# A change to a kernel

A Trainium2 kernel in raw Bass. Each change is traced through the code before it is run; then its result is given, and at the end why.

## The inputs

From the reference program:

~~~python
kernel_name = 'mk_macaron_d2_jaxref_r8_3e36d1'
~~~

The reference program's inputs, by name, type and shape:

~~~text
L0_attn_x: float32 [8, 256, 128]
L0_attn_Wqkv: float32 [384, 128]
L0_attn_Wout: float32 [128, 128]
L0_attn_bout: float32 [128]
L0_ffn_gate_w: float32 [128, 8]
L0_ffn_w1: float32 [8, 128, 512]
L0_ffn_w2: float32 [8, 512, 128]
L1_attn_W_q: float32 [128, 128]
L1_attn_b_q: float32 [128]
L1_attn_W_k: float32 [128, 128]
L1_attn_b_k: float32 [128]
L1_attn_W_v: float32 [128, 128]
L1_attn_b_v: float32 [128]
L1_attn_W_o: float32 [128, 128]
L1_attn_b_o: float32 [128]
L1_attn_rel_k_table: float32 [5, 8]
L1_attn_rel_v_table: float32 [5, 8]
L1_ffn_gate_W: float32 [8, 128]
L1_ffn_w1_e: float32 [8, 128, 512]
L1_ffn_w3_e: float32 [8, 128, 512]
L1_ffn_w2_e: float32 [8, 512, 128]
L1_ffn_w1_s: float32 [8, 128, 64]
L1_ffn_w3_s: float32 [8, 128, 64]
L1_ffn_w2_s: float32 [8, 64, 128]
~~~

## The kernel

This version passes the check below. Parts that the changes do not touch are left out, as marked.

~~~python
from contextlib import ExitStack
import numpy as np
import concourse.bass as bass
from concourse import mybir
FP32 = mybir.dt.float32
BF16 = mybir.dt.bfloat16
FP32R = mybir.dt.float32r
I32 = mybir.dt.int32
U32 = mybir.dt.uint32
ALU = mybir.AluOpType
ACT = mybir.ActivationFunctionType
AX = mybir.AxisListType
P = 128
B, S, D = 8, 256, 128
TPB = S // P
T = B * TPB
E = 8
F = 512
FT = F // P
NE = E + 1
# ... lines 21 to 32 stand in the diff
ROUNDS_0 = (range(0, 1), range(1, 2))
# ... lines 34 to 37 left out
CAP = 2 * S // E
# ... lines 39 to 42 left out
class Net:
    def __init__(self, nc, ctx):
        self.nc, self.ctx = nc, ctx
        self.x = self.sb("x_tokens", [P, T, D])
        self.xnT = self.sb("normed_T", [P, T * P])
        self.xn = self.sb("normed_pair", [P, TPB, D])
# ... lines 49 to 51 left out
        self.rstd = self.sb("ln_rstd", [P, T])
        self.minus_half = self.sb("minus_half", [P, T])
        self.ident = self.sb("ident", [P, P])
# ... lines 55 to 57 left out
        self.bank = [self.scores[:, n // 2, n % 2, :] for n in range(4)] + [b[:, :] for b in later]
        self.bankb = [b.bitcast(BF16) for b in self.bank]
        self.logit = self.sb("router_logit", [P, T, E])
        self.prob = self.sb("router_prob", [P, T, E])
# ... lines 62 to 76 left out
        views, at = {}, 0
        for name, (rows, columns, dt) in layout.items():
# ... lines 79 to 83 left out
    def shared(self, name):
# ... lines 85 to 87 left out
    def sb(self, name, shape, dt=FP32):
        return self.ctx.enter_context(self.nc.sbuf_tensor(name, shape, dt))
# ... lines 90 to 93 left out
    def sem(self, name):
        return self.ctx.enter_context(self.nc.semaphore(name))
class Landed:
    def __init__(self, net, name, many):
        self.sem, self.base = net.shared(name)
        net.counts[name] = self.base + 16 * many
    def at(self, n):
        return self.base + 16 * n
class Chain:
    def __init__(self, eng, sem, base=0):
        self.eng, self.sem, self.base, self.n = eng, sem, base, 0
# ... lines 105 to 110 left out
class Tally:
    def __init__(self, net, name, per, turns=B):
        self.sem, self.base = net.shared(name)
        self.new = self.base == 0
        self.per = per
        net.counts[name] = self.base + turns * per
    def prime(self, eng):
        if self.new:
            eng.sem_inc(self.sem, 1)
    def at(self, n, k):
        return n * self.per + (self.base + k + 1)
class Spread:
    def __init__(self, net, name):
        self.net = net
        self.first = net.ready is None
        groups = T // GROUP
        (self.own, self.own_at), (self.var_ready, self.var_at), (self.rstd_ready, self.rstd_at) = (
            net.shared(s) for s in ("norm_stats_steps", "norm_var_ready", "norm_rstd_ready"))
        for s, many in (("norm_stats_steps", 2 * groups), ("norm_var_ready", groups), ("norm_rstd_ready", groups)):
            net.counts[s] = net.counts.get(s, 0) + many
    def vector(self, dve, g):
        net, v = self.net, self.net.nc.vector
        tiles = range(g * GROUP, (g + 1) * GROUP)
        if self.first:
            dve.wait_ge(net.xload[g], 16)
        for t in tiles:
            ins = v.bn_stats(net.stats[:, t, :], net.x[:, t, :])
        ins.then_inc(self.own, 1)
        dve.wait_ge(self.own, self.own_at + 2 * g + 1)
        for t in tiles:
            ins = v.bn_aggr(net.mv[:, t, :], net.stats[:, t, :])
        ins.then_inc(self.own, 1)
        dve.wait_ge(self.own, self.own_at + 2 * g + 2)
        at = slice(g * GROUP, (g + 1) * GROUP)
        v.tensor_scalar_add(net.vareps[:, at], net.mv[:, at, 1], EPS).then_inc(self.var_ready, 1)
    def gpsimd(self, pool, groups=range(T // GROUP)):
        net = self.net
        for g in groups:
            pool.wait_ge(self.var_ready, self.var_at + g + 1)
            at = slice(g * GROUP, (g + 1) * GROUP)
            net.nc.gpsimd.tensor_tensor(net.rstd[:, at], net.vareps[:, at], net.minus_half[:, at],
                                        ALU.pow).then_inc(self.rstd_ready, 1)
# ... lines 153 to 161 stand in the diff
        self.xnT = Tally(net, "front_xnT", groups, 1)
# ... lines 163 to 190 stand in the diff
        v.tensor_tensor(net.logit[:, :, :], lg, net.rmax[:, :].unsqueeze(2).to_broadcast([P, T, E]),
                        ALU.subtract).then_inc(self.logit.sem, 1)
        dve.wait_ge(self.exps.sem, self.exps.at(0, 1))
        chain.then_wait(v.reduce_sum(net.rsum[:, :], net.prob[:, :, :], AX.X))
# ... lines 195 to 231 stand in the diff
                                       net.rstd[:, at], ALU.subtract, ALU.mult)
class ExpertChoice:
    def __init__(self, net, name, gate_w, w1, w2, loaded, weights=None, attention=None):
        self.net, self.gate_w, self.w1, self.w2, self.weights = net, gate_w, w1, w2, weights
        self.before = net.ready
        self.loaded = loaded
# ... lines 238 to 240 left out
        self.xn = Tally(net, "choice_xn", 2, HALVES)
        self.xnT_psum = Tally(net, "choice_xnT_psum", 2, HALVES)
        self.xnT = Tally(net, "choice_xnT", 2, HALVES)
        self.logits = Tally(net, "choice_logits", 1, HALVES)
        self.logit = Tally(net, "choice_logit", 1, HALVES)
        self.exps = Tally(net, "choice_exps", 1, HALVES)
        self.router_steps = Tally(net, "choice_router_steps", 5 + 1 + 2 * (CAP // 8) + 4, HALVES)
        self.probT_psum = Tally(net, "choice_probT_psum", 1, HALVES)
        self.picked = Tally(net, "choice_picked", 1, HALVES)
# ... lines 250 to 255 stand in the diff
        self.gathered = Tally(net, "choice_gathered", 2, pairs)
        self.xgT = Tally(net, "choice_xgT", 2, pairs)
        self.bcast = Tally(net, "choice_bcast", E // 2, pairs)
        self.spread = Tally(net, "choice_spread", E // 2, pairs)
# ... lines 260 to 265 left out
        self.added = Tally(net, "choice_added", 2, pairs)
        net.ready = (self.added.sem, self.added.at(pairs, 0))
# ... lines 268 to 271 left out
    def bank_of(self, h, k=0):
        return self.net.bank[4 + k if h == 0 else 7]
# ... lines 274 to 284 left out
        net, v, at = self.net, self.net.nc.vector, self.tiles_of(h)
# ... lines 286 to 292 left out
        net, v, at, chain = self.net, self.net.nc.vector, self.tiles_of(h), self.chains[h]
# ... lines 294 to 301 left out
        net, v = self.net, self.net.nc.vector
# ... lines 303 to 305 left out
        net, v, chain = self.net, self.net.nc.vector, self.chains[h]
# ... lines 307 to 311 left out
        net, v, chain = self.net, self.net.nc.vector, self.chains[h]
# ... lines 313 to 320 left out
        net, v, at = self.net, self.net.nc.vector, self.tiles_of(h)
# ... lines 322 to 327 left out
    def vector(self, dve):
        net, v = self.net, self.net.nc.vector
# ... lines 330 to 359 left out
        def spread(i, e):
# ... lines 361 to 399 left out
        def experts(i, more):
            for e in range(E + 2):
# ... lines 402 to 405 left out
                if i == 0:
# ... lines 407 to 412 stand in the diff
                if self.weights and not more and 1 <= e <= E:
                    self.weights.make_lower(dve, v, 0, e - 1)
            dve.wait_ge(self.summed.sem, self.summed.at(i, E))
            v.tensor_copy(net.accb[:, :, :], net.acc[:, :, :]).then_inc(self.added.sem, 1)
            dve.wait_ge(self.added.sem, self.added.at(i, 1))
# ... lines 418 to 421 left out
    def split_rows(self, pool, i):
        net, g = self.net, self.net.nc.gpsimd
        pool.wait_ge(self.gathered.sem, self.gathered.at(i, 0))
        for q in range(4):
            step = 3 * q
# ... lines 427 to 435 left out
    def gpsimd(self, pool):
        self.split_rows(pool, 0)
        self.group_front(pool, 1, 0)
        self.group_front(pool, 1, 1)
        self.split_rows(pool, 1)
    def later_pairs(self, pool):
# ... lines 442 to 449 stand in the diff
        self.net.nc.scalar.copy(self.net.half_xnT[h][:, k * width:(k + 1) * width], self.bank_of(h, k)
                                ).then_inc(self.xnT.sem, 1)
    def exponentials(self, act, h):
        at = self.tiles_of(h)
        act.wait_ge(self.logit.sem, self.logit.at(h, 1))
        self.net.nc.scalar.activation(self.net.prob[:, at, :], self.net.logit[:, at, :], ACT.Exp
                                      ).then_inc(self.exps.sem, 1)
    def scalar(self, act):
        net, nc = self.net, self.net.nc
# ... lines 459 to 478 left out
        def experts(i, more):
            for e in range(E + 1):
# ... lines 481 to 484 left out
                if i == 0 and 3 <= e < 5:
# ... lines 486 to 494 stand in the diff
                        self.weights.round_upper(1, e - 1)
# ... lines 496 to 499 left out
        net = self.net
# ... lines 501 to 508 left out
        net = self.net
# ... lines 510 to 516 left out
        net = self.net
# ... lines 518 to 524 left out
        net = self.net
# ... lines 526 to 531 left out
    def tensor(self, pe):
        net, nc, mm = self.net, self.net.nc, self.net.nc.tensor.matmul
# ... lines 534 to 583 left out
        def combine(i, e):
# ... lines 585 to 587 left out
            for tt in range(TPB):
                for b in range(2):
                    rows = slice(CAP * b, CAP * (b + 1))
# ... lines 591 to 593 left out
        def experts(i, more):
            for e in range(E + 2):
# ... lines 596 to 603 left out
                if e >= 2:
# ... lines 605 to 610 stand in the diff
                    self.turn_probabilities(pe, 1)
# ... lines 612 to 614 left out
def choice_buffers(net):
# ... lines 616 to 619 left out
    net.shared_upper = net.late_rounded[:, net.choice_at + CHOICE_WORDS - 2 * F:]
    net.rowsels = v["row_selectors"].rearrange("r (i m) -> r i m", i=2)
    net.posTb = [v["pick_number_T_bf16"][:, h * S:(h + 1) * S] for h in range(HALVES)]
    net.posT = v["pick_number_T"]
    front = net.kv2[:, :, :, :, :].rearrange("p a b c d -> p (a b c d)"), net.xnT
    net.half_normed = [f[:, 0:HALF * D].rearrange("p (t d) -> p t d", t=HALF) for f in front]
    net.half_xnT = [f[:, HALF * D:2 * HALF * D] for f in front]
    net.probT, net.leftT, net.gateT = v["prob_T"], v["left_T"], v["gate_T"]
    net.pos = v["pick_number"].rearrange("p (t e) -> p t e", e=E)
    net.y = v["pick_results"].rearrange("p (a d) -> p a d", a=2)
    net.xnq = net.prod2[:, :, :, :].rearrange("p a b d -> p (a b) d")
    net.pick = net.xnT_upper.rearrange("p (q e k) -> p q e k", q=4, e=E)
    parts = net.xnT_lower[:, 0:2 * 4 * D].rearrange("p (i q d) -> p i q d", i=2, q=4)
    net.xnq_upper, net.xnq_lower = parts[:, 0], parts[:, 1]
    third = net.choice_at // 3
    net.back = net.late[:, third:2 * third].rearrange("p (a k) -> p a k", a=4)
    net.xgT = net.late[:, 2 * third:3 * third].rearrange("p (e b k) -> p e b k", e=E, b=2)
    net.numbers = net.sb("numbers_row", [P, CAP])
    net.number_col = net.sb("numbers_column", [P, 1])
    net.choice_steps = net.sem("choice_constants_steps")
    net.choice_const = net.sem("choice_constants_ready")
# ... lines 641 to 653 left out
        ins = g.affine_select(out=part, in_=part, compare_op=ALU.is_equal, fill=0.0, base=-2 * E * i,
                              pattern=[[-1, E], [-E, 2], [0, CAP]], channel_multiplier=1)
# ... lines 656 to 660 left out
    at = T * D
    net.normed_rows = v["normed"].rearrange("p (t d) -> p t d", t=T)
    net.back_rows = net.late[:, 0:T * TOP * D].rearrange("p (t k d) -> p t k d", t=T, k=TOP)
    after = T * D + 2 * 2 * P
    net.block_rows = net.late[:, after:after + FETCHED * D].rearrange("p (s d) -> p s d", s=FETCHED)
    net.block_T = net.late_rounded[:, at:at + 4 * P].rearrange("p (i s k) -> p i s k", i=2, s=2)
    net.at_row = v["at_row"].rearrange("p (s k) -> p s k", s=RING)
    net.in_block = v["in_block"].rearrange("p (c i b) -> p c i b", c=T * TOP, i=2)
    net.which_block = net.xnT[:, 0:T * TOP * BLOCKS].rearrange("p (c b) -> p c b", c=T * TOP)
    net.results = net.xnT[:, 0:SLOTS * D].rearrange("p (s d) -> p s d", s=SLOTS)
    net.hidden = net.hid[:, 0].rearrange("p (s f) k -> p s (f k)", s=2)
    net.hiddenT = net.hid[:, 1].rearrange("p (s f) k -> p s f k", s=2)
    net.place = net.sb("row_places", [P, T, TOP], U32)
    small = net.v[:, :, :, :].rearrange("p a b d -> p (a b d)")
    net.choice_gate = small[:, 0:32].rearrange("p (t k) -> p t k", k=TOP)
    net.choice_block = small[:, 32:64].rearrange("p (t k) -> p t k", k=TOP)
    net.choice_row = small[:, 64:96].rearrange("p (t k) -> p t k", k=TOP)
    net.choice_parts = small[:, 96:160].bitcast(U32).rearrange("p (i t k) -> p i t k", i=2, k=TOP)
    net.sorted = small[:, 160:160 + 2 * BLOCKS].rearrange("p (i b) -> p i b", i=2)
    net.source = small[:, 240:240 + BLOCKS].bitcast(U32)
# ... lines 681 to 710 left out
class WeightSplit:
    def __init__(self, net, whole, lower, uppers, loaded):
        self.net, self.whole, self.lower_parts, self.uppers, self.loaded = net, whole, lower, uppers, loaded
        self.upper_made = [net.sem(f"weights_{w}_upper") for w in (1, 3)]
        self.lower_made = net.sem("weights_lower_parts")
    def upper(self, w, e):
        routed, shared = self.uppers
        return routed[w][:, e, :] if e < E else shared[:, w * F:(w + 1) * F]
# ... lines 719 to 738 stand in the diff
        self.placed = Tally(net, "tokens_placed", 1, 1)
        self.at_row = Tally(net, "tokens_at_row", T * TOP // RING, 1)
        self.moved = Tally(net, "tokens_moved", T * TOP, 1)
# ... lines 742 to 758 left out
        net.ready = (self.added.sem, self.added.at(1, 0))
    def group_done(self, g):
        return self.added.sem, self.added.at(0, (3, 5, 7, 8)[g])
    def sync(self, sp):
        net = self.net
# ... lines 764 to 771 stand in the diff
        for g, landed in enumerate(self.back):
            at = slice(g * GROUP, (g + 1) * GROUP)
            sp.dma_start(net.back_rows[:, at, :, :].rearrange("p t k d -> p t (k d)"), results[:, at, :]
                         ).then_inc(landed.sem, 16)
    def vector(self, dve):
        net, v = self.net, self.net.nc.vector
        if self.before:
            dve.wait_ge(*self.before)
        else:
            dve.wait_ge(net.const, 4)
        for t in (self.front.xn, self.front.lower, self.front.logit, self.router_steps, self.selected, self.placed,
# ... lines 783 to 792 stand in the diff
            dve.wait_ge(self.turned.sem, self.turned.at(0, max(i - 1, 0)))
            v.tensor_tensor(net.hidden[:, i % 2, :], net.sil[:, i % 2, :], net.bank[2 + i % 2],
                            ALU.mult).then_inc(self.gated.sem, 1)
# ... lines 796 to 799 left out
        def out(i):
# ... lines 801 to 807 left out
            slot, turn = n % SLOTS, n // SLOTS
# ... lines 809 to 812 left out
        def step(i):
            if i + 1 < len(self.units):
                gated(i + 1)
            ahead = i + 2 - self.first_block
            if 0 <= ahead < BLOCKS:
                rows_lower(ahead)
            if i >= 1:
                out(i - 1)
        def at_rows(r):
            if r:
                dve.wait_ge(self.moved.sem, self.moved.at(0, r * RING))
# ... lines 824 to 838 stand in the diff
            at = slice(g * GROUP, (g + 1) * GROUP)
            dve.wait_ge(self.back[g].sem, self.back[g].at(1))
            v.tensor_tensor(net.back_rows[:, at, 0, :], net.back_rows[:, at, 0, :], net.back_rows[:, at, 1, :],
                            ALU.add).then_inc(self.added.sem, 1)
# ... lines 843 to 845 left out
    def add_back(self, dve, g, steps):
        net, at = self.net, slice(g * GROUP, (g + 1) * GROUP)
        dve.wait_ge(self.out.sem, self.out.at(1, 0))
# ... lines 849 to 855 stand in the diff
        by_expert = [t.rearrange("p (e t) -> p e t", e=E) for t in temp]
# ... lines 857 to 869 stand in the diff
        chain(v.tensor_tensor(net.gate[:, :, :], net.left[:, :, :], net.prob[:, :, :], ALU.mult))
# ... lines 871 to 878 left out
        chain.then_wait(v.tensor_tensor(by_expert[0], by_expert[1], by_expert[0], ALU.subtract))
        chain.then_wait(v.reduce_sum(net.blocks[:, :], by_expert[2], AX.X))
        chain.then_wait(v.tensor_tensor_scan(net.block_end[:, :], net.blocks[:, :], net.blocks[:, :], 0.0, ALU.add,
                                             ALU.max))
# ... lines 883 to 889 stand in the diff
        later, both = net.rmax, net.rsum
        chain(v.reduce_max(later[:, :], by_tile[1], AX.X))
        chain.then_wait(v.reduce_sum(both[:, :], by_tile[1], AX.X))
        chain(v.tensor_tensor(net.place[:, :, 0], both[:, :], later[:, :], ALU.subtract))
        chain.then_wait(v.tensor_copy(net.place[:, :, 1], later[:, :]))
        chain(v.tensor_scalar(net.choice_parts[:, 0], net.place[:, :, :], 7, None, ALU.logical_shift_right))
# ... lines 896 to 901 stand in the diff
        chain(v.reduce_sum(net.choice_gate[:, :, 1], by_tile[2], AX.X))
        chain.then_wait(v.tensor_tensor(by_tile[3], net.gate[:, :, :], by_tile[2], ALU.subtract))
        chain(v.reduce_sum(net.choice_gate[:, :, 0], by_tile[3], AX.X))
        every = [P, T * TOP, BLOCKS]
# ... lines 906 to 911 stand in the diff
    def block_experts(self, dve, chain):
        net, v = self.net, self.net.nc.vector
        after = net.accb[0:1, :, :].rearrange("p a d -> p (a d)")[:, 0:BLOCKS * E].rearrange("p (n e) -> p n e", e=E)
        chain.then_wait(v.tensor_tensor(after, net.block_numbers[0:1, :].unsqueeze(2).to_broadcast([1, BLOCKS, E]),
                                        net.block_end[0:1, :].unsqueeze(1).to_broadcast([1, BLOCKS, E]), ALU.is_ge))
        number = net.acc[0:1, 0, 0:BLOCKS]
        chain.then_wait(v.reduce_sum(number, after, AX.X))
        v.tensor_scalar(net.expert_of[:, :], number, float(E - 1), float(F), ALU.min,
                        ALU.mult).then_inc(self.experts.sem, 1)
    def block_sources(self, dve, chain):
# ... lines 922 to 929 left out
        v.tensor_scalar(net.source[:, :], net.source[:, :], 1, None,
                        ALU.logical_shift_right).then_inc(self.indexed.sem, 1)
    def gpsimd(self, pool):
        net, g = self.net, self.net.nc.gpsimd
        self.front.spread.gpsimd(pool)
        def fetch(b):
            slot = b % FETCHED
            if b >= FETCHED:
                pool.wait_ge(self.rowsT.sem, self.rowsT.at(0, b - FETCHED + 1))
            source = bass.IndirectOffsetOnAxis(ap=net.source[:, b:b + 1], axis=0)
            g.indirect_dma_start(net.block_rows[:, slot, :], None, self.token_rows, source
                                 ).then_inc(self.fetched[slot].sem, 16)
        for landed in self.stored:
            pool.wait_ge(landed.sem, landed.at(1))
        pool.wait_ge(self.indexed.sem, self.indexed.at(0, 1))
        for b in range(FETCHED):
            fetch(b)
        for b in range(BLOCKS):
            slot = b % SLOTS
            pool.wait_ge(self.out.sem, self.out.at(0, self.first_block + b + 1))
            target = bass.IndirectOffsetOnAxis(ap=net.target[:, b:b + 1], axis=0)
            g.indirect_dma_start(self.result_rows, target, net.results[:, slot, :], None,
                                 bounds_check=T * P * TOP - 1, oob_is_err=False).then_inc(self.returned[slot].sem, 16)
            if b + FETCHED < BLOCKS:
                fetch(b + FETCHED)
    def scalar(self, act):
# ... lines 956 to 966 stand in the diff
# ... lines 967 to 972 left out
        def rows_upper(b):
            act.wait_ge(self.rowsT.sem, self.rowsT.at(0, b + 1))
            if b >= 2:
                act.wait_ge(self.up.sem, self.up.at(0, 2 * (self.first_block + b - 2) + 2))
            nc.scalar.copy(net.block_T[:, 0, b % 2, :], net.bank[7][:, 0:P]).then_inc(self.rows_upper.sem, 1)
        silu(0)
        for i in range(len(self.units) + 1):
            if i >= 1:
# ... lines 981 to 986 stand in the diff
    def tensor(self, pe):
        net, nc, mm = self.net, self.net.nc, self.net.nc.tensor.matmul
        if not self.before:
            pe.wait_ge(net.const, 4)
# ... lines 991 to 997 stand in the diff
# ... lines 998 to 1004 left out
        def halves(w, i):
# ... lines 1006 to 1009 left out
            return (self.weights.uppers[0][w].rearrange("p e f -> p (e f)")[:, at],
                    self.weights.lower_parts[w][:, :, :].rearrange("p e f -> p (e f)")[:, at])
        def up(i):
# ... lines 1013 to 1019 stand in the diff
                high, low = net.block_T[:, 0, n % 2, :], net.block_T[:, 1, n % 2, :]
            for w in range(2):
                bank = net.bank[2 * w + i % 2]
                upper, lower = halves(w, i)
# ... lines 1024 to 1044 left out
        def down(i):
# ... lines 1046 to 1048 left out
            for f in range(FT):
                if kind == "shared":
                    w2 = self.w2[:, E, f, :]
                else:
                    w2 = self.w2[:, :, :, :].rearrange("p e f d -> p (e f d)")[:, bass.ds(expert[i] + f * D, D)]
# ... lines 1054 to 1056 left out
        def move(c):
# ... lines 1058 to 1061 left out
            mm(net.bank[7][:, 3 * P:3 * P + 2 * BLOCKS], net.at_row[:, c % RING, :],
               net.in_block[:, c, :, :].rearrange("p i b -> p (i b)"), start=(c == 0),
               stop=(c == T * TOP - 1)).then_inc(self.moved.sem, 1)
        up(0)
# ... lines 1066 to 1071 stand in the diff
                turn_rows(ahead)
            if i >= 1:
# ... lines 1074 to 1083 stand in the diff
MASKED = slice(51, 58)
# ... lines 1085 to 1087 left out
class Attention:
    def __init__(self, net, name, rel, w):
# ... lines 1090 to 1143 left out
    def vector(self, dve):
# ... lines 1145 to 1154 left out
        def normalise(n):
            dve.wait_ge(self.xnT_psum.sem, self.xnT_psum.at(n, 0))
            for tt in range(TPB):
                t = n * TPB + tt
                at = slice(t, t + 1) if isinstance(t, int) else bass.ds(t, 1)
                ins = v.tensor_scalar(net.xn[:, tt, :], net.x[:, at, :].rearrange("p a d -> p (a d)"),
                                      net.mv[:, at, 0], net.rstd[:, at], ALU.subtract, ALU.mult)
            ins.then_inc(self.xn.sem, 1)
# ... lines 1163 to 1174 left out
        def split(n, b, chain, between=lambda: None, then=lambda: None):
# ... lines 1176 to 1354 left out
    def gpsimd(self, pool):
        net, g = self.net, self.net.nc.gpsimd
        self.biased.prime(pool)
        self.spread.gpsimd(pool)
        pool.wait_ge(*self.w["loaded"])
        for n in range(B):
            if self.follow and n == B - 1:
                self.follow.group_front(pool, 0, 0)
            xt = net.x[:, n * TPB:(n + 1) * TPB, :]
            pool.wait_ge(self.xn.sem, self.xn.at(n, 1))
            g.tensor_tensor(xt, xt, self.w["bias"].unsqueeze(1).to_broadcast([P, TPB, D]),
                            ALU.add).then_inc(self.biased.sem, 1)
        if self.follow:
            self.follow.group_front(pool, 0, 1)
            pool.wait_ge(self.stacks.sem, self.stacks.at(B - 1, 1))
# ... lines 1370 to 1390 left out
        def exponentials(n):
            for i in range(len(self.units)):
                act.wait_ge(self.b_scored.sem, self.b_scored.at(n, i + 1))
                act.wait_ge(self.pv.sem, self.pv.at(n, max(i - 1, 0)))
                nc.scalar.activation(net.pT[:, i % 2, :, :], net.scores[:, 1], ACT.Exp).then_inc(self.exps.sem, 1)
                if i == self.units_first:
                    by_head(n, 0)
                if self.follow and n == B - 2 and i < 2:
                    self.follow.copy_group(act, 0, i)
            by_head(n, 1)
# ... lines 1401 to 1410 left out
        def step(n, b, with_max, with_front):
            special(n, b)
            if self.follow and n == B - 1:
                self.follow.exponentials(act, 0)
            shifted_queries(n)
            if not (isinstance(n, int) and n == 0):
                turned(n - 1)
            if with_front:
                normed(n + 2)
            exponentials(n)
            if with_front:
                stacked(n + 2, b, range(4))
            if not with_max:
                turned(n)
# ... lines 1425 to 1684 left out
def build(nc, x, l0_qkv, l0_out, l0_bout, l1_q, l1_k, l1_v, l1_bq, l1_bk, l1_bv, l1_out, l1_bout, rel_k, rel_v,
          l0_gate, l0_w1, l0_w2, l1_gate, l1_w1, l1_w3, l1_w2, l1_s1, l1_s3, l1_s2, out, stages=range(6)):
    with ExitStack() as ctx:
# ... lines 1688 to 1691 left out
        l1_gate_sb = net.sb("l1_gate_w", [P, E])
        l1_w1_sb, w1_lower = net.sb_twice("l1_w1", [P, NE, F])
        l1_w3_sb, w3_lower = net.sb_twice("l1_w3", [P, NE, F])
        l1_w2_sb = net.sb("l1_w2", [P, NE, FT, D])
# ... lines 1696 to 1712 left out
        causal = dict(qkv=net.wqkv1[:, :], out=l1_wout[:, :], bias=l1_bias[:, :], loaded=(att_loaded, 4 * 16),
                      mask=((slice(P - 1, P), net.causal[:, 0, P - 1:P]), (slice(0, P), net.causal[:, 1, :])),
                      maskT=((slice(0, 1), net.causal[:, 2, 0:1]), (slice(0, P), net.causal[:, 3, :])))
        made = []
        weights = WeightSplit(net, (l1_w1_sb, l1_w3_sb), (w1_lower, w3_lower), l1_upper, (l1_loaded, 6 * 16))
# ... lines 1718 to 1732 stand in the diff
        def _(sp):
            for g, loaded in enumerate(net.xload):
                at = slice(g * GROUP, (g + 1) * GROUP)
                sp.dma_start(net.x[:, at, :], x.rearrange("b (a p) d -> p (b a) d", p=P)[:, at, :]).then_inc(loaded, 16)
# ... lines 1737 to 1812 left out
def kernel(**inputs):
# ... lines 1814 to 1817 left out
    for name in _INS:
# ... lines 1819 to 1821 left out
        args.append(nc.dram_tensor(f"in_{name}", a.shape, mybir.dt.from_np(a.dtype), kind="ExternalInput").ap())
# ... lines 1823 to 1826 left out
~~~

## The check

Each version is built for the chip and then run in the instruction-level simulator with its race detector on. The run must end, and the outputs must be finite and agree with the reference within bounds. A version can fail by a data race, a semaphore race, a deadlock, NaN or inf, wrong values, a read of memory that it has not written, or a refusal by the build. The simulator fills memory that was never written with NaN and refuses most reads of bytes that still belong to an earlier tile.

## Change 1, to the kernel above

~~~diff
--- before.py
+++ after.py
@@ -21,12 +21,13 @@
 SHARED = 0.5 * 0.5 / 8
 GROUP = 4
 TOP = 2
-LEAD = 11
 RING = 8
 BLOCKS = (T * P * TOP + E * (P - 1)) // P
 FETCHED = 12
 SLOTS = 16
 NOWHERE = 1 << 20
+EARLY = 3
+LATE = 1
 HALVES = 2
 HALF = T // HALVES
 ROWS = B // HALVES * E
@@ -153,9 +154,9 @@
     def wait(self, dve, g):
         dve.wait_ge(self.rstd_ready, self.rstd_at + g + 1)
 class Front:
-    def __init__(self, net, name, gate_w, loaded, normed, split=False):
-        self.net, self.gate_w, self.loaded, self.normed, self.split = net, gate_w, loaded, normed, split
-        groups = T // GROUP
+    def __init__(self, net, name, gate_w, normed, early):
+        self.net, self.gate_w, self.normed, self.early = net, gate_w, normed, early
+        groups = T // GROUP - early
         self.spread = Spread(net, name)
         self.xn = Tally(net, "front_xn", groups, 1)
         self.xnT_psum = Tally(net, "front_xnT_psum", groups, 1)
@@ -163,28 +164,78 @@
         self.logits = Tally(net, "front_logits", 1, 1)
         self.logit = Tally(net, "front_logit", 1, 1)
         self.exps = Tally(net, "front_exps", 1, 1)
-        if split:
-            self.lower = Tally(net, "front_lower", T // GROUP, 1)
-    def vector(self, dve, chain, between=lambda g: None):
+        self.lower = Tally(net, "front_lower", groups, 1)
+        if early:
+            self.early_xn = net.sem("early_front_xn")
+            self.early_xnT_psum = net.sem("early_front_xnT_psum")
+            self.early_xnT = net.sem("early_front_xnT")
+            self.early_lower = net.sem("early_front_lower")
+    def rows(self, g):
+        if g < self.early and g == 2:
+            return self.net.xnq
+        return self.normed[:, g * GROUP:(g + 1) * GROUP, :]
+    def xn_ready(self, g):
+        return (self.early_xn, g + 1) if g < self.early else (self.xn.sem, self.xn.at(0, g - self.early + 1))
+    def lower_ready(self, g):
+        return (self.early_lower, g + 1) if g < self.early else (self.lower.sem, self.lower.at(0, g - self.early + 1))
+    def columns(self, g):
+        return slice(g * GROUP * P, (g + 1) * GROUP * P)
+    def early_statistics(self, dve, g):
+        self.spread.vector(dve, g)
+    def early_rows(self, pool, g):
+        self.spread.gpsimd(pool, range(g, g + 1))
+        self.spread.wait(pool, g)
+        for q in range(GROUP):
+            ins = normalise(self.net.nc.gpsimd, self.net, self.rows(g)[:, q, :], g * GROUP + q)
+        ins.then_inc(self.early_xn, 1)
+    def early_turn(self, pe, g):
+        net = self.net
+        pe.wait_ge(self.early_xn, g + 1)
+        if g:
+            pe.wait_ge(self.early_xnT, g)
+        for q in range(GROUP):
+            ins = net.nc.tensor.transpose(net.bank[7][:, q * P:(q + 1) * P], self.rows(g)[:, q, :], net.ident[:, :])
+        ins.then_inc(self.early_xnT_psum, 1)
+    def early_copy(self, act, g):
+        net, nc = self.net, self.net.nc
+        act.wait_ge(self.early_xnT_psum, g + 1)
+        nc.scalar.copy(net.xnT[:, self.columns(g)], net.bank[7])
+        nc.scalar.copy(net.xnT_upper[:, self.columns(g)], net.bank[7]).then_inc(self.early_xnT, 1)
+    def early_lower_part(self, pool, g):
+        net, at = self.net, self.columns(g)
+        pool.wait_ge(self.early_xnT, g + 1)
+        net.nc.gpsimd.tensor_tensor(net.xnT_lower[:, at], net.xnT[:, at], net.xnT_upper[:, at],
+                                    ALU.subtract).then_inc(self.early_lower, 1)
+    def early_logits(self, pe):
+        pe.wait_ge(*self.net.gates_loaded)
+        pe.wait_ge(self.early_xnT, self.early)
+        for t in range(self.early * GROUP):
+            self.tile_logits(t)
+    def tile_logits(self, t):
+        net = self.net
+        return net.nc.tensor.matmul(net.bank[7][:, t * E:(t + 1) * E], net.xnT[:, t * P:(t + 1) * P], self.gate_w,
+                                    start=True, stop=True)
+    def vector(self, dve, chain, unit):
         net, v = self.net, self.net.nc.vector
+        first, groups = self.early, T // GROUP
         def lower(g):
-            at = slice(g * GROUP * P, (g + 1) * GROUP * P)
-            dve.wait_ge(self.xnT.sem, self.xnT.at(0, g + 1))
+            at = self.columns(g)
+            dve.wait_ge(self.xnT.sem, self.xnT.at(0, g - first + 1))
             v.tensor_tensor(net.xnT_lower[:, at], net.xnT[:, at], net.xnT_upper[:, at],
                             ALU.subtract).then_inc(self.lower.sem, 1)
-        self.spread.vector(dve, 0)
-        for g in range(T // GROUP):
-            if (g + 1) * GROUP < T:
+        self.spread.vector(dve, first)
+        if first:
+            unit()
+        for g in range(first, groups):
+            if g + 1 < groups:
                 self.spread.vector(dve, g + 1)
             self.spread.wait(dve, g)
             for t in range(g * GROUP, (g + 1) * GROUP):
-                ins = normalise(net.nc.vector, net, self.normed[:, t, :], t)
+                ins = normalise(v, net, self.normed[:, t, :], t)
             ins.then_inc(self.xn.sem, 1)
-            between(g)
-            if self.split and g:
+            if g > first:
                 lower(g - 1)
-        if self.split:
-            lower(T // GROUP - 1)
+        lower(groups - 1)
         dve.wait_ge(self.logits.sem, self.logits.at(0, 1))
         lg = net.bank[7][:, 0:T * E].rearrange("p (t e) -> p t e", e=E)
         chain.then_wait(v.reduce_max(net.rmax[:, :], lg, AX.X))
@@ -195,37 +246,40 @@
         chain.then_wait(v.reciprocal(net.rsum[:, :], net.rsum[:, :]))
         chain.then_wait(v.tensor_tensor(net.prob[:, :, :], net.prob[:, :, :],
                                         net.rsum[:, :].unsqueeze(2).to_broadcast([P, T, E]), ALU.mult))
-    def scalar(self, act, between=lambda g: None):
+    def bank_of(self, g):
+        return self.net.bank[6 if self.early else g]
+    def copies(self, act):
         net, nc = self.net, self.net.nc
-        width = GROUP * P
-        for g in range(T // GROUP):
-            between(g)
-            act.wait_ge(self.xnT_psum.sem, self.xnT_psum.at(0, g + 1))
-            at = slice(g * width, (g + 1) * width)
-            ins = nc.scalar.copy(net.xnT[:, at], net.bank[g])
-            if self.split:
-                ins = nc.scalar.copy(net.xnT_upper[:, at], net.bank[g])
-            ins.then_inc(self.xnT.sem, 1)
+        for g in range(self.early, T // GROUP):
+            act.wait_ge(self.xnT_psum.sem, self.xnT_psum.at(0, g - self.early + 1))
+            at = self.columns(g)
+            nc.scalar.copy(net.xnT[:, at], self.bank_of(g))
+            nc.scalar.copy(net.xnT_upper[:, at], self.bank_of(g)).then_inc(self.xnT.sem, 1)
+    def exponentials(self, act):
+        net = self.net
         act.wait_ge(self.logit.sem, self.logit.at(0, 1))
-        nc.scalar.activation(net.prob[:, :, :], net.logit[:, :, :], ACT.Exp).then_inc(self.exps.sem, 1)
+        net.nc.scalar.activation(net.prob[:, :, :], net.logit[:, :, :], ACT.Exp).then_inc(self.exps.sem, 1)
+    def turn(self, pe, g):
+        net = self.net
+        pe.wait_ge(*self.xn_ready(g))
+        for q in range(GROUP):
+            ins = net.nc.tensor.transpose(self.bank_of(g)[:, q * P:(q + 1) * P], self.normed[:, g * GROUP + q, :],
+                                          net.ident[:, :])
+        ins.then_inc(self.xnT_psum.sem, 1)
+    def group_logits(self, pe, g):
+        pe.wait_ge(*self.net.gates_loaded)
+        pe.wait_ge(self.xnT.sem, self.xnT.at(0, g - self.early + 1))
+        for t in range(g * GROUP, (g + 1) * GROUP):
+            ins = self.tile_logits(t)
+        if g + 1 == T // GROUP:
+            ins.then_inc(self.logits.sem, 1)
     def tensor(self, pe):
-        net, nc = self.net, self.net.nc
         groups = T // GROUP
         for g in range(groups + 1):
             if g < groups:
-                pe.wait_ge(self.xn.sem, self.xn.at(0, g + 1))
-                for q in range(GROUP):
-                    ins = nc.tensor.transpose(net.bank[g][:, q * P:(q + 1) * P],
-                                              self.normed[:, g * GROUP + q, :], net.ident[:, :])
-                ins.then_inc(self.xnT_psum.sem, 1)
-            if g == 0:
-                pe.wait_ge(*self.loaded)
-                continue
-            pe.wait_ge(self.xnT.sem, self.xnT.at(0, g))
-            for t in range((g - 1) * GROUP, g * GROUP):
-                ins = nc.tensor.matmul(net.bank[7][:, t * E:(t + 1) * E], net.xnT[:, t * P:(t + 1) * P], self.gate_w,
-                                       start=True, stop=True)
-        ins.then_inc(self.logits.sem, 1)
+                self.turn(pe, g)
+            if g:
+                self.group_logits(pe, g - 1)
 def normalise(ops, net, dst, t):
     at = slice(t, t + 1)
     return ops.tensor_scalar(dst, net.x[:, at, :].rearrange("p a d -> p (a d)"), net.mv[:, at, 0],
@@ -250,6 +304,7 @@
         self.turned = Tally(net, "choice_turned", 1, HALVES)
         self.routed = Tally(net, "choice_routed", 1, HALVES)
         self.chains = [None] * HALVES
+        self.heir = None
         pairs = B // 2
         self.prepared = Tally(net, "choice_prepared", 4, pairs)
         self.split_steps = Tally(net, "choice_split_steps", 12, pairs)
@@ -407,6 +462,12 @@
                     second_half_probabilities(e)
                 if i == 1:
                     second_half_choice(e)
+                if self.heir and i == 2 and e in (3, 6):
+                    dve.wait_ge(self.added.sem, self.added.at(1, 2))
+                    self.heir.front.early_statistics(dve, e // 3 - 1)
+                if self.heir and i == 3 and e == 0:
+                    dve.wait_ge(self.added.sem, self.added.at(2, 2))
+                    self.heir.front.early_statistics(dve, 2)
                 tile = e - (PREPARE_LATE if i == 1 else 2)
                 if more and 0 <= tile < 4:
                     prepare_tile(i + 1, tile)
@@ -442,8 +503,15 @@
         self.split_rows(pool, 2)
         self.split_rows(pool, 3)
         if self.weights:
+            g, front = self.net.nc.gpsimd, self.heir.front
+            for w in range(2):
+                self.weights.make_lower(pool, g, w, E)
+            for group in range(EARLY):
+                front.early_rows(pool, group)
             for e in range(E):
-                self.weights.make_lower(pool, self.net.nc.gpsimd, 1, e)
+                self.weights.make_lower(pool, g, 1, e)
+                if e in (3, 5, 7):
+                    front.early_lower_part(pool, (e - 3) // 2)
     def copy_group(self, act, h, k):
         width = GROUP * P
         act.wait_ge(self.xnT_psum.sem, self.xnT_psum.at(h, k + 1))
@@ -486,9 +554,12 @@
                     self.copy_group(act, 1, e - 3)
                 if i == 0 and e == 6:
                     self.exponentials(act, 1)
+                if self.weights and i == 2 and e in (3, 5):
+                    act.wait_ge(*self.weights.loaded)
+                    self.weights.round_upper((e - 3) // 2, E)
+                if self.heir and i == 3 and e in (2, 4, 6):
+                    self.heir.front.early_copy(act, e // 2 - 1)
                 if self.weights and not more:
-                    if e == 0:
-                        act.wait_ge(*self.weights.loaded)
                     if e < E:
                         self.weights.round_upper(0, e)
                     if e >= 1:
@@ -605,6 +676,10 @@
                     combine(i, e - 2)
                 if i == 0 and e in (2, 4):
                     self.turn_group(pe, 1, e // 2 - 1)
+                if self.heir and i == 3 and e in (1, 3, 5):
+                    self.heir.front.early_turn(pe, e // 2)
+                if self.heir and i == 3 and e == 7:
+                    self.heir.front.early_logits(pe)
                 if i == 0 and e == 5:
                     self.router_logits(pe, 1)
                 if i == 0 and e == 7:
@@ -719,20 +794,24 @@
     def round_upper(self, w, e):
         self.net.nc.scalar.copy(self.upper(w, e), self.whole[w][:, e, :]).then_inc(self.upper_made[w], 1)
     def make_lower(self, eng, ops, w, e):
-        eng.wait_ge(self.upper_made[w], e + 1)
+        eng.wait_ge(self.upper_made[w], 1 if e == E else e + 2)
         ops.tensor_tensor(self.lower_parts[w][:, e, :], self.whole[w][:, e, :], self.upper(w, e),
                           ALU.subtract).then_inc(self.lower_made, 1)
 class TokenChoice:
-    def __init__(self, net, name, gate_w, w2, weights, first):
-        self.net, self.w2, self.weights, self.first = net, w2, weights, first
+    def __init__(self, net, name, gate_w, w2, weights, expert=None):
+        self.net, self.w2, self.weights = net, w2, weights
         self.before = net.ready
-        self.front = Front(net, name, gate_w, net.gates_loaded, net.normed_rows, split=True)
+        self.late = LATE if expert else 0
+        lead_units = 12 + self.late
+        if expert:
+            expert.heir = self
+        self.front = Front(net, name, gate_w, net.normed_rows, EARLY if expert else 0)
         self.token_rows = net.nc.dram_tensor(f"{name}_normed", (T * P, D), FP32).ap()
         self.result_rows = net.nc.dram_tensor(f"{name}_results", (T * P * TOP, D), FP32).ap()
-        lead = [("shared", t) for t in range(LEAD)]
-        self.units = lead + [("routed", b) for b in range(BLOCKS)] + [("shared", t) for t in range(LEAD, T)]
+        lead = [("shared", t) for t in range(lead_units)]
+        self.units = lead + [("routed", b) for b in range(BLOCKS)] + [("shared", t) for t in range(lead_units, T)]
         n = len(self.units)
-        self.first_block = LEAD
+        self.first_block = lead_units
         self.router_steps = Tally(net, "tokens_router_steps", 40, 1)
         self.selected = Tally(net, "tokens_selected", 1, 1)
         self.counted = Tally(net, "tokens_counted", 1, 1)
@@ -764,8 +843,8 @@
         rows = self.token_rows.rearrange("(t p) d -> p t d", p=P)
         for g, landed in enumerate(self.stored):
             at = slice(g * GROUP, (g + 1) * GROUP)
-            sp.wait_ge(self.front.xn.sem, self.front.xn.at(0, g + 1))
-            sp.dma_start(rows[:, at, :], net.normed_rows[:, at, :]).then_inc(landed.sem, 16)
+            sp.wait_ge(*self.front.xn_ready(g))
+            sp.dma_start(rows[:, at, :], self.front.rows(g)).then_inc(landed.sem, 16)
         for slot, landed in enumerate(self.returned):
             sp.wait_ge(landed.sem, landed.at(len(range(slot, BLOCKS, SLOTS))))
         results = self.result_rows.rearrange("(t p k) d -> p t (k d)", p=P, k=TOP)
@@ -783,10 +862,6 @@
                   self.experts, self.gated, self.out, self.rows_lower, self.at_row, self.indexed, self.added):
             t.prime(dve)
         chain = Chain(dve, self.router_steps.sem, self.router_steps.at(0, 0))
-        if self.first:
-            for w in range(2):
-                self.weights.make_lower(dve, v, w, E)
-        self.front.vector(dve, chain)
         def gated(i):
             dve.wait_ge(self.act.sem, self.act.at(0, i + 1))
             dve.wait_ge(self.up.sem, self.up.at(0, 2 * i + 2))
@@ -824,15 +899,22 @@
             row = net.choice_row[:, :, :].rearrange("p t k -> p (t k)")[:, r * RING:(r + 1) * RING]
             v.tensor_tensor(net.at_row[:, :, :], net.row_numbers[:, :].unsqueeze(1).to_broadcast([P, RING, P]),
                             row.unsqueeze(2).to_broadcast([P, RING, P]), ALU.is_equal).then_inc(self.at_row.sem, 1)
-        self.token_choice(dve, chain, lambda: gated(0), lambda: step(0), lambda: step(1))
-        for i in range(2, 6):
-            step(i)
-            at_rows(i - 2)
-        self.block_experts(dve, chain)
-        step(6)
+        def unit(i):
+            if i < 0:
+                gated(0)
+            else:
+                step(i)
+        late = self.late
+        self.front.vector(dve, chain, lambda: gated(0))
+        self.token_choice(dve, chain, lambda i: unit(late + i))
+        for r in range(T * TOP // RING):
+            at_rows(r)
+            if r + 1 == T * TOP // RING:
+                self.block_experts(dve, chain)
+            step(late + 4 + r)
         self.block_sources(dve, chain)
         assert chain.n == self.router_steps.per, chain.n
-        for i in range(7, len(self.units) + 1):
+        for i in range(late + 8, len(self.units) + 1):
             step(i)
         groups = T // GROUP
         for g in range(groups):
@@ -849,7 +931,7 @@
         dve.wait_ge(self.added.sem, self.added.at(0, steps - 1))
         net.nc.vector.tensor_tensor(net.x[:, at, :], net.x[:, at, :], net.back_rows[:, at, 0, :],
                                     ALU.add).then_inc(self.added.sem, 1)
-    def token_choice(self, dve, chain, after_best, after_chosen, after_blocks):
+    def token_choice(self, dve, chain, unit):
         net, v = self.net, self.net.nc.vector
         temp = [net.acc[:, k, :] for k in range(4)]
         by_tile = [t.rearrange("p (t e) -> p t e", e=E) for t in temp]
@@ -857,13 +939,13 @@
         for t in range(T):
             ins = v.max(net.top8[:, t, :], net.prob[:, t, :])
         chain.then_wait(ins)
-        after_best()
+        unit(-1)
         chain.then_wait(v.memset(net.top8[:, :, TOP:8], -3.0))
         for t in range(T):
             ins = v.match_replace(net.left[:, t, :], net.top8[:, t, :], net.prob[:, t, :], TAKEN)
         chain.then_wait(ins)
         v.tensor_scalar(net.chosen[:, :, :], net.left[:, :, :], 0.0, None, ALU.is_lt).then_inc(self.selected.sem, 1)
-        after_chosen()
+        unit(0)
         taken = net.logit
         chain(v.tensor_scalar(taken[:, :, :], net.left[:, :, :], 0.0, None, ALU.is_lt))
         chain.then_wait(v.tensor_scalar(net.left[:, :, :], net.left[:, :, :], 0.0, 0.25, ALU.is_lt, ALU.mult))
@@ -883,7 +965,7 @@
         chain.then_wait(v.tensor_tensor(net.blocks[:, :], net.block_end[:, :], net.blocks[:, :], ALU.subtract))
         chain.then_wait(v.scalar_tensor_tensor(by_expert[0], net.blocks[:, :].unsqueeze(2).to_broadcast([P, E, T]),
                                                float(P), by_expert[0], ALU.mult, ALU.add))
-        after_blocks()
+        unit(1)
         within = net.bank[7][:, P:2 * P].rearrange("p (t e) -> p t e", e=E)
         chain.then_wait(v.tensor_tensor(by_tile[1], within, temp[0].rearrange("p (e t) -> p t e", e=E), ALU.add))
         chain.then_wait(v.tensor_tensor(by_tile[1], by_tile[1], taken[:, :, :], ALU.mult))
@@ -896,6 +978,7 @@
         chain.then_wait(v.tensor_scalar(net.choice_parts[:, 1], net.place[:, :, :], P - 1, None, ALU.bitwise_and))
         chain(v.tensor_copy(net.choice_block[:, :, :], net.choice_parts[:, 0]))
         chain.then_wait(v.tensor_copy(net.choice_row[:, :, :], net.choice_parts[:, 1]))
+        unit(2)
         chain.then_wait(v.tensor_tensor(by_tile[2], by_tile[1], later[:, :].unsqueeze(2).to_broadcast([P, T, E]),
                                         ALU.is_equal))
         chain.then_wait(v.tensor_tensor(by_tile[2], by_tile[2], net.gate[:, :, :], ALU.mult))
@@ -906,6 +989,7 @@
         flat = lambda c: c[:, :, :].rearrange("p t k -> p (t k)").unsqueeze(2).to_broadcast(every)
         chain.then_wait(v.tensor_tensor(net.which_block, net.block_numbers[:, :].unsqueeze(1).to_broadcast(every),
                                         flat(net.choice_block), ALU.is_equal))
+        unit(3)
         v.tensor_tensor(net.in_block[:, :, 0, :], net.which_block, flat(net.choice_number), ALU.mult)
         v.tensor_tensor(net.in_block[:, :, 1, :], net.which_block, flat(net.choice_gate),
                         ALU.mult).then_inc(self.placed.sem, 1)
@@ -956,11 +1040,9 @@
         net, nc = self.net, self.net.nc
         for t in (self.front.xnT, self.front.exps, self.act, self.hidT, self.rows_upper):
             t.prime(act)
-        if self.first:
-            act.wait_ge(*self.before)
-            for w in range(2):
-                self.weights.round_upper(w, E)
-        self.front.scalar(act)
+        if not self.front.early:
+            self.front.copies(act)
+            self.front.exponentials(act)
         def silu(i):
             act.wait_ge(self.up.sem, self.up.at(0, 2 * i + 1))
             act.wait_ge(self.gated.sem, self.gated.at(0, max(i - 1, 0)))
@@ -981,6 +1063,10 @@
                 hidden_T(i - 1)
             if i + 1 < len(self.units):
                 silu(i + 1)
+            if self.front.early and i == 0:
+                self.front.copies(act)
+            if self.front.early and i == 1:
+                self.front.exponentials(act)
             ahead = i + 2 - self.first_block
             if 0 <= ahead < BLOCKS:
                 rows_upper(ahead)
@@ -991,7 +1077,8 @@
         for t in (self.front.xnT_psum, self.front.logits, self.counted, self.up, self.turned, self.down, self.rowsT,
                   self.moved):
             t.prime(pe)
-        self.front.tensor(pe)
+        if not self.front.early:
+            self.front.tensor(pe)
         pe.wait_ge(*self.weights.loaded)
         pe.wait_ge(self.weights.lower_made, 2 * NE)
         expert = {}
@@ -1013,7 +1100,7 @@
             kind, n = self.units[i]
             pe.wait_ge(self.gated.sem, self.gated.at(0, max(i - 1, 0)))
             if kind == "shared":
-                pe.wait_ge(self.front.lower.sem, self.front.lower.at(0, n // GROUP + 1))
+                pe.wait_ge(*self.front.lower_ready(n // GROUP))
                 high, low = (part[:, n * P:(n + 1) * P] for part in (net.xnT_upper, net.xnT_lower))
             else:
                 pe.wait_ge(self.rows_lower.sem, self.rows_lower.at(0, n + 1))
@@ -1066,6 +1153,10 @@
         for i in range(len(self.units) + 1):
             if i + 1 < len(self.units):
                 up(i + 1)
+            if self.front.early and i == 0:
+                self.front.turn(pe, T // GROUP - 1)
+            if self.front.early and i == 1:
+                self.front.group_logits(pe, T // GROUP - 1)
             ahead = i + 2 - self.first_block
             if 0 <= ahead < BLOCKS:
                 read_expert(ahead)
@@ -1074,10 +1165,11 @@
                 down(i - 1)
             if i < len(self.units):
                 turn_hidden(i)
-            if i == 0:
+            if i == self.late:
                 count()
-            if 3 <= i < 3 + T * TOP // RING:
-                for c in range((i - 3) * RING, (i - 2) * RING):
+            r = i - 4 - self.late
+            if 0 <= r < T * TOP // RING:
+                for c in range(r * RING, (r + 1) * RING):
                     move(c)
 VS = 32
 ST = 64
@@ -1718,15 +1810,15 @@
         def l0_ffn(name, weights):
             made.append(ExpertChoice(net, name, l0_gate_sb[:, :], l0_w1_sb, l0_w2_sb, (l0_loaded, 2 * 16), weights,
                                      made[-1] if made else None))
-        def l1_ffn(name, first):
-            made.append(TokenChoice(net, name, l1_gate_sb[:, :], l1_w2_sb, weights, first))
+        def l1_ffn(name, expert):
+            made.append(TokenChoice(net, name, l1_gate_sb[:, :], l1_w2_sb, weights, expert))
         for stage in stages:
             if stage in (0, 2):
                 l0_ffn(f"l0_ffn_{stage}", weights if stage == 2 else None)
             if stage in (1, 4):
                 made.append(Attention(net, f"attn_{stage}", stage == 4, causal if stage == 4 else patched))
             if stage in (3, 5):
-                l1_ffn(f"l1_ffn_{stage}", stage == 3)
+                l1_ffn(f"l1_ffn_{stage}", made[-1] if stage == 3 else None)
         first_attention = next((stage for stage in made if isinstance(stage, Attention)), None)
         block = ctx.enter_context(nc.Block())
         @block.sync
~~~

### Trace

1. The hunks in order.
- Constants: `LEAD` removed, `EARLY = 3`, `LATE = 1` added.
- `Front`: `early` groups with four new semaphores (`early_xn`, `early_xnT_psum`, `early_xnT`, `early_lower`). Groups 0 to 2 are normalised by the Pool engine, turned into bank 7, copied by ScalarE and split by Pool. Tallies now cover `T // GROUP - early` groups.
- `Front.vector/copies/exponentials/turn/group_logits/tensor`: only group 3 remains for stage 3, in bank 6, with `unit()` put between statistics and rows.
- `ExpertChoice`: `heir`, early calls at i = 2 and 3 on DVE, Pool, ACT and PE. Shared weights are rounded and split earlier.
- `make_lower`: the wait becomes 1 for E and e + 2 otherwise.
- `TokenChoice`: `late`, `lead_units` 13 or 12, store sources, unit scheduling, `early` branches on ACT and PE, and `count`/`move` indices.
- `build`: stage 3 receives `made[-1]`, the choice stage.

2. Is the early source of x final? T = 16 and GROUP = 4, so group g is pair g of the expert choice. `added` has per = 2, so `at(1, 2)` is base + 5, which is `at(2, 0)`, the end of pair 1. At i = 2, e = 3 and 6, groups 0 and 1 are taken after that wait; at i = 3, e = 0, `at(2, 2)` covers group 2. These waits are followed by reads of finished tiles only.

3. The weight counts. ACT does `round_upper(w, E)` at i = 2, e = 3 and 5, before any `round_upper(w, e)` at i = 3. So `upper_made[w]` is 1 after E and e + 2 after expert e, matching `1 if e == E else e + 2`. `lower_made` still sums to 18: Pool 2 for E and 8 for w = 1, DVE 8 for w = 0. `act.wait_ge(*self.weights.loaded)` moved in front of the first rounding. The count holds.

4. Early rows on Pool. `early_rows(pool, g)` runs `self.spread.gpsimd(pool, range(g, g + 1))`, which waits `var_at + g + 1`, writes `rstd[:, 4g:4g+4]`, and increments `rstd_ready`. Then `self.spread.wait(pool, g)` waits `rstd_at + g + 1`. With R = `rstd_at`, the values are R+1, R+2, R+3 after groups 0, 1, 2. The rows read SBUF operands only, which Pool may do. The destinations are `normed_rows` and, for g = 2, `xnq`. The layout of `normed` is left out, so its overlap with the choice buffers cannot be checked.

5. Early turn, copy, lower. PE at e = 1, 3, 5 waits `early_xn` g + 1, and for g > 0 also `early_xnT` g before refilling bank 7. ACT at e = 2, 4, 6 waits `early_xnT_psum`. The semaphore is on the second of two ACT copies, and that queue is strict FIFO. `early_logits` waits for three copies before writing bank 7 columns 0 to 95; group 3 later fills 96 to 127. Other users of banks 6 and 7 during pair 3 lie in lines left out.

6. Could stage 3 deadlock on its order? `up(0)` needs `early_lower` 1 and `lower_made` 18, all made in stage 2. ACT `silu(0)` needs only `up(0)`, so DVE `gated(0)` runs. PE at i = 0 issues `up(1)`, then `turn(3)`, which needs DVE's rows; DVE makes those after `gated(0)`. ACT at i = 0 does `silu(1)` then `copies`. PE at i = 1 does `up(2)` (needs `gated(0)`), then the logits of group 3. ACT at i = 1 does `hidden_T(0)`, `silu(2)`, `exponentials`; DVE's `logit` feeds that. No cycle shows in the printed lines.

7. Who makes rstd of group 3 in stage 3, and under what count? The diff does not touch `TokenChoice.gpsimd`, whose first action is `self.front.spread.gpsimd(pool)`. The default is `groups=range(T // GROUP)`, so Pool runs groups 0, 1, 2, 3 again, after it already ran 0, 1, 2 in `early_rows`.
- Trip g = 0: the wait `var_at + 1` is already met; Pool rewrites `rstd[:, 0:4]` and the semaphore becomes R+4.
- g = 1 and 2: R+5 and R+6, again without waiting.
- g = 3: waits `var_at + 4`, writes `rstd[:, 12:16]`, giving R+7.

8. What does DVE wait for? In `Front.vector` with `first = 3`, DVE runs `self.spread.vector(dve, 3)`, `unit()`, then `self.spread.wait(dve, 3)`, which waits `rstd_ready >= R + 3 + 1 = R+4`. That value is reached by the repeated group 0, not by group 3. DVE then runs `normalise(v, net, ..., t)` for t = 12 to 15, reading `net.rstd[:, 12:16]`.

9. Does some other wait order the group 3 write before that read? `gated(0)` waits `act` and `up`, which lead back through PE to `lower_made` and `early_lower`. Those Pool increments come before `TokenChoice.gpsimd` starts, so they carry no later Pool write. Pool waits on DVE's `var_ready`, which orders DVE's statistics before the write and nothing after it. Pool's R+4 increment belongs to an earlier instruction than the group 3 write. The engines run separately and meet only through semaphores, as the Trainium skill states in its architecture overview. So DVE's read of `rstd[:, 12:16]` and Pool's write of it are unordered.

10. Would the values be right in practice? `gated(0)` takes an expert unit, so Pool may well finish first, and finite correct numbers are possible. Order is still absent. Every `rstd_ready` increment comes from Pool in program order, so the R+4 increment is always the same one; the fault is the memory access rather than ambiguity between increments.

11. Stage 5 inherits the excess. `Spread.__init__` adds only `groups` = 4 to `net.counts["norm_rstd_ready"]`, so its base is R+4 while the semaphore stands at R+7. Its waits for groups 0 to 2 can be met before Pool computes them: the same fault, met later.

12. Remaining places. Stage 5 has `early` = 0 and `late` = 0; `token_choice` calls `unit(-1)`, which is `gated(0)`, then steps 0 to 3, then 4 to 7 with `at_rows`, so no unit is skipped. Stage 3 runs steps 0 to 4, then 5 to 8, then from 9. For the early groups SP stores wait `early_xn` g + 1 and read `rows(g)`, matching.

13. Weighing. The repeated Pool groups shift `rstd_ready` by three, so DVE's stage 3 wait covers the wrong write. The missing order exists on every schedule and should be reported by the race detector, ahead of any stage 5 effect. Forecast: a data race on `ln_rstd` between Pool and DVE.

Verdict before the run: it fails with a data race (chance of passing: 6 in 100).

### Result

The version failed with a data race.

~~~text
RaceCondition: Single-core race (core 0)
READ(ln_rstd) without proper synchronization with prior op WRITE(ln_rstd) which is Pool instruction #223, but this READ is only synchronized with Pool instructions through #220.
Prior Instruction I-513 :  PL TensorTensor wait:S[norm_var_ready]>=16 out=[dt.float32@ln_rstd_set+12:[[16, 128], [1, 4]]] in=[dt.float32@ln_var_eps_set+12:[[16, 128], [1, 4]], dt.float32@minus_half_set+12:[[16, 128], [1, 4]]] op=AluOpType.pow  update:S[norm_rstd_ready]++1
Current Instruction I-2834 : DVE TensorScalarPtr wait:S[norm_rstd_ready]>=16 out=[dt.float32@stacks_and_choice_set+1536:[[7168, 128], [1, 128]]] in=[dt.float32@x_tokens_set+1536:[[2048, 128], [1, 128]], dt.float32@ln_mean_var_set+24:[[32, 128], [2, 1]], dt.float32@ln_rstd_set+12:[[16, 128], [1, 1]]] op0=AluOpType.subtract reverse0=False op1=AluOpType.mult reverse1=False apply_transpose=False is_tensor_scalar_addr=False is_scalar_tensor_tensor=False is_tensor_tensor_scan=False negate_second_output=False 
~~~

## Trying a fix

Steps 7 and 8 found this fault. Pool #223, I-513, is the repeated pass's write of `ln_rstd` columns 12 to 15; DVE I-2834 waits `norm_rstd_ready` >= 16, which Pool #220, the repeated group 0, already supplies. `TokenChoice.gpsimd` must run only the groups from `early` on, which also mends step 11's excess.

~~~diff
--- before.py
+++ after.py
@@ -1016,5 +1016,5 @@
     def gpsimd(self, pool):
         net, g = self.net, self.net.nc.gpsimd
-        self.front.spread.gpsimd(pool)
+        self.front.spread.gpsimd(pool, range(self.front.early, T // GROUP))
         def fetch(b):
             slot = b % FETCHED
~~~

Stage 3 now raises `norm_rstd_ready` three times early and once late, four in all, as `Spread.__init__` counts. The value 16 then comes only from the group 3 write, and stage 5, with `early` = 0, still runs all four groups. Nothing else waits on the removed writes in the printed lines. The remaining risk is a second fault in the reuse of `xnq`, `normed_rows`, `xnT` or banks 6 and 7, whose other users are partly left out. Chance of passing: 80 in 100.

The patched version passed the check.

The run confirms the range: the race is gone and no other report follows; the patched version was not run on a chip. The patch cures the fault and gives up only three repeated `rstd` writes, so the early groups and the interleaved units stay. The printed lines show no other place to mend.

## Why change 1 failed

The deciding rule is the code's own arithmetic: a wait for a count covers the increment that reaches it and what that engine finished before, not a later write. The Trainium skill's architecture overview adds that engines synchronise only through semaphores.

In the kernel before the change `TokenChoice.gpsimd` was the only call that ran stage 3's groups in the printed lines, and it ran each once, so each wait's count was reached by its own group's write.

A chip could read stale `rstd` too, since nothing holds DVE back; whether timing would expose it was not tested.

The trace in hindsight. Steps 7 to 9 decided it, and they hold.

Step 11 is false where it gives stage 5 the base R+4 and semaphore value R+7; the excess of three itself would carry on. Stage 4 is an `Attention` whose `gpsimd` also calls `self.spread.gpsimd(pool)`, so with R = 12 the base 16 against 19 belongs to stage 4. Stage 5 would likely start from base 20 against 23, which rests on lines of `Attention` left out. The failing run stopped before either could show, and the patched version lacks the excess.

The result agrees with step 10: the access is unordered whatever the timing. Steps 4 and 5 left the buffer and bank overlaps to lines not printed; the patched version shows no report there.

To carry over. When part of a counted loop moves to an earlier stage, check that the old call that ran the whole range is shortened, and recount which trip's increment reaches each wait on the shared semaphore.
